# A change to a kernel

A Trainium2 kernel in raw Bass. Each change is traced through the code before it is run; then its result is given, and at the end why.

## The inputs

The reference program's inputs, by name, type and shape:

~~~text
x: float32 [8, 128, 256]
ctx_2048: float32 [8, 128, 256]
L0_xattn_Wh: float32 [2, 128, 128]
L0_xattn_wg_w: float32 [256, 256]
L0_xattn_wo_w: float32 [256, 256]
L0_xattn_gn_gamma: float32 [256]
L0_xattn_gn_beta: float32 [256]
L0_ffn_weight: float32 [256, 256]
L1_xattn_ln_w: float32 [256]
L1_xattn_ln_b: float32 [256]
L1_xattn_wq: float32 [2048, 256]
L1_xattn_wq_scale: float32 []
L1_xattn_q_in_scale: float32 [256]
L1_xattn_wqx: float32 [2048, 256]
L1_xattn_wqx_scale: float32 []
L1_xattn_qx_in_scale: float32 [256]
L1_xattn_wk: float32 [1024, 256]
L1_xattn_wk_scale: float32 []
L1_xattn_k_in_scale: float32 [256]
L1_xattn_wv: float32 [1024, 256]
L1_xattn_wv_scale: float32 []
L1_xattn_v_in_scale: float32 [256]
L1_xattn_w_kv_x: float32 [2048, 256]
L1_xattn_qln_w: float32 [128]
L1_xattn_qln_b: float32 [128]
L1_xattn_kln_w: float32 [128]
L1_xattn_kln_b: float32 [128]
L1_xattn_qxln_w: float32 [128]
L1_xattn_qxln_b: float32 [128]
L1_xattn_kxln_w: float32 [128]
L1_xattn_kxln_b: float32 [128]
L1_xattn_wproj: float32 [256, 4096]
L1_xattn_proj_w_scale: float32 []
L1_xattn_proj_in_scale: float32 []
L1_xattn_proj_smooth: float32 [4096]
L1_ffn_gate_w: float32 [16, 256]
L1_ffn_w1: bfloat16 [16, 176, 256]
L1_ffn_w2: bfloat16 [16, 256, 176]
L1_ffn_w3: bfloat16 [16, 176, 256]
L1_ffn_sw1: bfloat16 [352, 256]
L1_ffn_sw2: bfloat16 [256, 352]
L1_ffn_sw3: bfloat16 [352, 256]
~~~

## The kernel

This version passes the check below. Parts that the changes do not touch are left out, as marked.

~~~python
from contextlib import ExitStack
import concourse.bass as bass
from concourse import mybir
P = 128
F32 = mybir.dt.float32
F32R = mybir.dt.float32r
BF16 = mybir.dt.bfloat16
I16 = mybir.dt.int16
I32 = mybir.dt.int32
ALU = mybir.AluOpType
ACT = mybir.ActivationFunctionType
AX = mybir.AxisListType.X
FP8_MAX = 448.0
FP8_MIN_NORMAL = 2.0 ** -6
MAGIC_F32 = 1.5 * 2.0 ** 20
MAGIC_BF16 = 1.5 * 2.0 ** 4
SEMAPHORES = """
x_loaded ctx_loaded l0w_loaded ffnw_loaded ident_zero consts_ready gn_loaded ln_loaded out_stored
# ... lines 19 to 32 stand in the diff
    NB, S, D = x.shape
    KB = D // P
    H = Wh.shape[0]
    T = NB * S
    NCH = w_all.shape[1] // 512
# ... lines 38 to 40 left out
    CB = wprojT.shape[0] // P
# ... lines 42 to 45 left out
    assert S == P and D == 256 and H == KB and CB == 32
    with ExitStack() as ctx:
        sem = {n: ctx.enter_context(nc.semaphore(n)) for n in SEMAPHORES}
        def sb(name, shape, dt=F32, where=ctx):
            return where.enter_context(nc.sbuf_tensor(name, shape, dt))
        x_tok = sb("x_tok", [P, NB, D])
        ident = sb("ident", [P, P])
        nhalf = sb("nhalf", [P, 8])
        small = sb("small", [P, 512])
        with ExitStack() as a:
# ... lines 56 to 80 stand in the diff
            qkT = sb("qkT", [P, 2, 6, P], where=a)
            prob = sb("prob", [P, 2, 4, P], where=a)
            pTs = sb("pTs", [P, 4, P], where=a)
            yb = sb("yb", [P, 512], BF16, a)
            ym = sb("ym", [P, 512], BF16, a)
            zq = sb("zq", [P, 2, 4, P], BF16, a)
            xn1 = sb("xn1", [P, D], where=a)
            lnT = sb("lnT", [P, KB, P], where=a)
# ... lines 89 to 91 left out
            ctile = sb("ctile", [P, KB, P], where=a)
        with ExitStack() as m:
# ... lines 94 to 106 left out
        bank = [ctx.enter_context(nc.psum_tensor(f"bank{i}", [P, 512], F32)) for i in range(8)]
# ... lines 108 to 119 left out
        mv = cols(48, NB, 2)
        rstd = cols(64, NB)
        amax = cols(72, 16)
        amr = cols(88, 16)
        am4 = cols(104, 16)
# ... lines 125 to 129 left out
        insc = cols(404, KB, 4)
        wsc = cols(140, 4)
        wrow = cols(144, KB, 4)
        rsin = cols(152, 4, KB)
        lnwb = cols(412, 2, KB)
        qlnt = cols(416, 4, 2)
        smt = cols(424, CB)
        rsm = cols(204, CB)
        pjs = cols(236, 2)
        pjp = cols(238, 1)
        wmean = cols(240, 2, 8)
# ... lines 141 to 149 left out
        var8 = cols(330, NB)
# ... lines 151 to 157 left out
        wmean2 = cols(364, 2, 8)
        wkm = cols(380, KB, 16)
        stage_loaded = [sem["stage0_loaded"], sem["stage1_loaded"], sem["stage2_loaded"], sem["stage3_loaded"]]
        experts_loaded = [sem["experts0_loaded"], sem["experts1_loaded"], sem["experts2_loaded"]]
        def after(e, s, n):
            if not isinstance(n, int) or n > 0:
                e.wait_ge(s, n)
        def bc(ap, shape):
# ... lines 166 to 171 stand in the diff
        @block.sync
        def _(sp):
            sp.dma_start(x_tok[:], x.rearrange("b s d -> s b d")).then_inc(sem["x_loaded"], 16)
            sp.dma_start(ctx_all[:], ctxT.rearrange("(k p) t -> p k t", p=P)).then_inc(sem["ctx_loaded"], 16)
            sp.dma_start(wl0[:, 0, :, 0:P], Wh.rearrange("h d e -> d h e")).then_inc(sem["l0w_loaded"], 16)
            sp.dma_start(wl0[:, 1], wg.rearrange("(k p) n -> p k n", p=P)).then_inc(sem["l0w_loaded"], 16)
            sp.dma_start(wl0[:, 2], wo.rearrange("(k p) n -> p k n", p=P)).then_inc(sem["l0w_loaded"], 16)
            sp.dma_start(decay[:], decayT.rearrange("h t s -> t h s")).then_inc(sem["l0w_loaded"], 16)
            sp.dma_start(gb[:, 0], gamma.rearrange("(a n) -> a n", a=1).to_broadcast([P, D])).then_inc(sem["gn_loaded"], 16)
            sp.dma_start(gb[:, 1], beta.rearrange("(a n) -> a n", a=1).to_broadcast([P, D])).then_inc(sem["gn_loaded"], 16)
            sp.dma_start(ffw[:].rearrange("p (k o) q -> p k (o q)", k=KB),
                         ffn_wT.rearrange("(k p) n -> p k n", p=P)).then_inc(sem["ffnw_loaded"], 16)
            sp.dma_start(vectors, channel_vectors).then_inc(sem["ln_loaded"], 16)
            sp.dma_start(wsc, w_scales.rearrange("(a v) -> a v", a=1).to_broadcast([P, 4])).then_inc(sem["ln_loaded"], 16)
            sp.dma_start(pjs, proj_scales.rearrange("(a v) -> a v", a=1).to_broadcast([P, 2])).then_inc(sem["ln_loaded"], 16)
            w_v = w_all.rearrange("(k p) (c n) -> p c k n", p=P, n=512)
# ... lines 188 to 203 stand in the diff
                sp.wait_ge(sem["kv_mm"], b * UN)
                sp.dma_start(ctile[:], c_v[:, :, bass.ds(b * P, P)]).then_inc(sem["ctile_loaded"], 16)
            with sp.Fori(0, NB) as b:
                sp.wait_ge(sem["out_ready"], b + 1)
                sp.dma_start(out.rearrange("b s d -> s b d")[:, bass.ds(b, 1), :], x_tok[:, bass.ds(b, 1), :]).then_inc(sem["out_stored"], 16)
            sp.wait_ge(sem["out_stored"], 16 * NB)
        @block.gpsimd
        def _(pool):
# ... lines 212 to 216 left out
            pool.wait_ge(sem["consts_ready"], 2)
            def power(dst, src, n, ready, count, done):
                pool.wait_ge(ready, count)
                pool.tensor_tensor(dst, src, nhalf[:, 0:n], ALU.pow).then_inc(done, 1)
# ... lines 221 to 234 stand in the diff
                power(nrs[:, 1:2], nvr[:, 1:2], 1, sem["n2_var"], nb1, sem["n2_rstd"])
            def input_y(b1, versions):
                pool.wait_ge(sem["lnT_saved"], KB * b1)
                after(pool, sem["xq_cross_done"], b1 - 1)
                for v in versions:
                    pool.tensor_tensor(n_yb[:, v].rearrange("p (k t) -> p k t", k=KB), lnT[:],
                                       rsin[:, v].unsqueeze(2).to_broadcast([P, KB, P]), ALU.mult).then_inc(sem["n_y"], 1)
            def finish_xq_self(b1):
                pool.wait_ge(sem["n_sum"], b1)
                after(pool, sem["kv_mm"], (b1 - 1) * UN - 1)
                for v in (0, 2, 3):
                    pool.tensor_tensor(xq[:, v].rearrange("p k t -> p (k t)"), n_yb[:, v], n_mg[:, v], ALU.subtract)\
                        .then_inc(sem["xq_self_done"], 1)
            def finish_xq_cross(b1):
                after(pool, sem["kv_mm"], (b1 - 1) * UN)
# ... lines 250 to 259 left out
                                   ALU.mult).then_inc(sem["p_done"], 1)
# ... lines 261 to 283 left out
            pool.wait_ge(sem["kv_mm"], NB * UN)
            pool.dma_start(gw[:], gate_wT.rearrange("(k p) e -> p k e", p=P)).then_inc(sem["g_loaded"], 16)
# ... lines 286 to 294 left out
            power(mrs, mvr, 1, sem["m_var"], 1, sem["m_rstd"])
            with pool.Fori(1, NB) as b:
                power(mrs, mvr, 1, sem["m_var"], b + 1, sem["m_rstd"])
        @block.tensor
        def _(pe):
# ... lines 300 to 318 left out
            for b in range(NB):
                pe.wait_ge(sem["xn_done"], b + 1)
                after(pe, sem["xnT_saved"], b - 1)
                transposed_pair(bank[b % 2], xn[:, b]).then_inc(sem["xnT_mm"], 1)
            pe.wait_ge(sem["kt_saved"], 4)
            for j in range(4):
                half, h = j // 2, j % 2
                pe.wait_ge(sem["xnT_saved"], 4 * half + 4)
                after(pe, sem["qt_saved"], j - 1)
                pe.matmul(bank[2 + j % 2][:, :], wl0[:, 0, h, 0:P], xnT[:, h, half * 512:(half + 1) * 512],
                          start=True, stop=True).then_inc(sem["qt_mm"], 1)
            pe.wait_ge(sem["qt_saved"], 4)
            for h in range(H):
                for b in range(NB):
# ... lines 333 to 338 stand in the diff
                half, h = j // 2, j % 2
# ... lines 340 to 351 stand in the diff
                    after(pe, sem["wyT_saved"], b - 1)
                    transposed_pair(bank[b % 2], xn[:, b]).then_inc(sem["wyT_mm"], 1)
                if b >= 1:
                    c = b - 1
                    pe.wait_ge(sem["wyT_saved"], c + 1)
                    if c >= 2:
                        pe.wait_ge(sem["x1_done"], c - 1)
                    else:
                        pe.wait_ge(sem["o_saved"], 4)
                    for k in range(KB):
                        mm = pe.matmul(bank[4 + c % 2][:, 0:D], xnT[:, k, c * P:(c + 1) * P], wl0[:, 2, k],
                                       start=(k == 0), stop=(k == KB - 1))
# ... lines 364 to 372 stand in the diff
                    c = b - 1
                    pe.wait_ge(sem["xdT_saved"], c + 1)
                    after(pe, sem["f_bf"], c - 1)
                    for k in range(KB):
                        mm = pe.matmul(bank[2 + c % 2][:, 0:D], xnT[:, k, c * P:(c + 1) * P],
                                       ffw[:, 2 * k:2 * k + 2], start=(k == 0), stop=(k == KB - 1))
                    mm.then_inc(sem["f_mm"], 1)
            pe.wait_ge(sem["w_lo"], NCH)
            pe.wait_ge(sem["kvx_done"], KB)
            pe.wait_ge(sem["pj_l"], CB // 4)
            pe.wait_ge(sem["f_bf"], NB)
            pe.wait_ge(sem["xdT_saved"], NB)
            def norm_transpose(b1):
                pe.wait_ge(sem["n2_norm"], b1)
                after(pe, sem["lnT_saved"], KB * (b1 - 1))
                for k in range(KB):
                    mm = pe.transpose(pTk[:, 256 + k * P:256 + (k + 1) * P], xn1[:, k * P:(k + 1) * P], ident[:])
                mm.then_inc(sem["lnT_mm"], 1)
            def project(n, s, b):
                g, cross = s // 2, s % 2
                if s == 0:
                    pe.wait_ge(sem["xq_self_done"], 3 * b + 1)
                if s == 1:
                    pe.wait_ge(sem["xq_cross_done"], b + 1)
                after(pe, sem["qn_done"], n)
                ver = 1 if cross else 0
# ... lines 399 to 401 left out
                mm.then_inc(sem["q_mm"], 1)
                if s == 0:
                    pe.wait_ge(sem["xq_self_done"], 3 * b + 3)
                after(pe, sem["kn_done"], n)
                after(pe, sem["v_saved"], n)
                if s == 1:
                    pe.wait_ge(sem["ctile_loaded"], (b + 1) * 16)
# ... lines 409 to 418 left out
                mm.then_inc(sem["kv_mm"], 1)
            def transpose_qk(n, s):
                pe.wait_ge(sem["qn_done"], n + 1)
                pe.wait_ge(sem["kn_done"], n + 1)
                after(pe, sem["kT_saved"], n)
# ... lines 424 to 426 left out
                mm.then_inc(sem["t_mm"], 1)
            def scores(n, s):
                pe.wait_ge(sem["kT_saved"], n + 1)
                after(pe, sem["exp_done"], n)
                for h in range(4):
                    mm = pe.matmul(pS[:, h * P:(h + 1) * P], qkT[:, s % 2, h], qkT[:, s % 2, 4 + h // 2], start=True, stop=True)
                mm.then_inc(sem["s_mm"], 1)
            def transpose_p(n, s):
                pe.wait_ge(sem["p_done"], n + 1)
                after(pe, sem["pT_saved"], n)
                for h in range(4):
                    mm = pe.transpose(pPT[:, h * P:(h + 1) * P], prob[:, s % 2, h], ident[:])
                mm.then_inc(sem["pt_mm"], 1)
            def values(n, s):
                pe.wait_ge(sem["pT_saved"], n + 1)
                pe.wait_ge(sem["v_saved"], n + 1)
                after(pe, sem["y_out"], n)
# ... lines 444 to 446 left out
                mm.then_inc(sem["o_mm2"], 1)
            def out_proj(n, s, b):
                pe.wait_ge(sem["z_done"], n + 1)
                if s == 0:
                    after(pe, sem["x3_done"], b)
# ... lines 452 to 457 left out
                mm.then_inc(sem["r_mm"], 1)
# ... lines 459 to 474 left out
                    pe.wait_ge(sem["lnT_saved"], KB * (b + 2))
# ... lines 476 to 478 left out
            pe.wait_ge(sem["lnT_saved"], KB)
# ... lines 480 to 486 left out
            pe.wait_ge(sem["x3_done"], NB)
            pe.wait_ge(sem["g_loaded"], 16)
            pa, pb2, ph, pacc, pmix = bank[0:2], bank[2:4], bank[4:6], bank[6], bank[7]
            def gate_and_transpose(b):
                pe.wait_ge(sem["m_norm"], b + 1)
                after(pe, sem["g_exp"], b)
                for k in range(KB):
                    mm = pe.transpose(pmix[:, k * P:(k + 1) * P], mn[:, k * P:(k + 1) * P], ident[:])
                mm.then_inc(sem["mT_mm"], 1)
                pe.wait_ge(sem["mT_saved"], b + 1)
                for k in range(KB):
                    mm = pe.matmul(pmix[:, 256:256 + NE], mT[:, k], gw[:, k], start=(k == 0), stop=(k == KB - 1))
                mm.then_inc(sem["g_mm"], 1)
            def up(n, p, b):
                if p == 0:
                    pe.wait_ge(sem["mT_lo"], b + 1)
                    pe.wait_ge(sem["mT_hi"], b + 1)
# ... lines 504 to 506 left out
                for ab, o, done in ((0, pa, sem["up_a"]), (1, pb2, sem["up_b"])):
# ... lines 508 to 518 left out
                mm.then_inc(sem["hT_mm"], 1)
# ... lines 520 to 529 left out
                mm.then_inc(sem["down_mm"], 1)
# ... lines 531 to 552 left out
        def _(act):
            copy = nc.scalar.activation
            for j in range(4):
                h, half = j // 2, j % 2
                act.wait_ge(sem["kt_mm"], j + 1)
                copy(KT[:, h, half * 512:(half + 1) * 512], bank[2 + j % 2][:, :], ACT.Copy).then_inc(sem["kt_saved"], 1)
            for j in range(4):
# ... lines 560 to 609 stand in the diff
                for k in range(KB):
                    copy(lnT[:, k], pTk[:, 256 + k * P:256 + (k + 1) * P], ACT.Identity,
                         scale=lnwb[:, 0, k:k + 1], bias=lnwb[:, 1, k:k + 1]).then_inc(sem["lnT_saved"], 1)
            def squares(n, s):
                after(act, sem["ssq_k"], n)
                act.wait_ge(sem["q_mm"], n + 1)
                copy(sq[:, 0:4], pQ[:, :].rearrange("p (h n) -> p h n", n=P), ACT.Square).then_inc(sem["sq_q"], 1)
                act.wait_ge(sem["kv_mm"], n + 1)
                copy(sq[:, 4:6], pKV[:, 0:256].rearrange("p (h n) -> p h n", n=P), ACT.Square).then_inc(sem["sq_k"], 1)
            def save_v(n, s):
                after(act, sem["o_mm2"], n - 3)
                copy(vv[:, s % 4], pKV[:, 256:512], ACT.Copy).then_inc(sem["v_saved"], 1)
            def save_qkT(n, s):
                act.wait_ge(sem["t_mm"], n + 1)
                after(act, sem["s_mm"], n - 1)
                v = 2 * (s % 2)
                copy(qkT[:, s % 2, 0:4], pTq[:, :].rearrange("p (h n) -> p h n", n=P), ACT.Identity,
                     scale=qlnt[:, v, 0:1], bias=qlnt[:, v, 1:2])
                copy(qkT[:, s % 2, 4:6], pTk[:, 0:256].rearrange("p (h n) -> p h n", n=P), ACT.Identity,
                     scale=qlnt[:, v + 1, 0:1], bias=qlnt[:, v + 1, 1:2]).then_inc(sem["kT_saved"], 1)
            def exps(n, s):
                act.wait_ge(sem["negmax_done"], n + 1)
                after(act, sem["pt_mm"], n - 1)
# ... lines 633 to 635 left out
                mm.then_inc(sem["exp_done"], 1)
            def save_pT(n, s):
                act.wait_ge(sem["pt_mm"], n + 1)
                after(act, sem["o_mm2"], n)
                copy(pTs[:], pPT[:, :].rearrange("p (h n) -> p h n", n=P), ACT.Copy).then_inc(sem["pT_saved"], 1)
# ... lines 641 to 663 left out
            act.wait_ge(sem["x3_done"], NB)
            def m_prepare(b):
                act.wait_ge(sem["mT_mm"], b + 1)
                after(act, sem["g_mm"], b)
                after(act, sem["mT_lo"], b)
                copy(mT[:], pmix[:, 0:256].rearrange("p (k t) -> p k t", k=KB), ACT.Copy).then_inc(sem["mT_saved"], 1)
                act.wait_ge(sem["g_mm"], b + 1)
                after(act, sem["g_sig"], b)
                copy(gt[:, 0, 0:NE], pmix[:, 256:256 + NE], ACT.Exp, scale=-1.0).then_inc(sem["g_exp"], 1)
            def split_x(b):
                act.wait_ge(sem["mT_saved"], b + 1)
                after(act, sem["up_b"], b * PAIRS)
                copy(mTh[:], mT[:], ACT.Copy).then_inc(sem["mT_hi"], 1)
            def silu(n, p):
                back = {0: 1, 1: 3}.get(p, 2)
                act.wait_ge(sem["up_a"], n + 1)
# ... lines 680 to 683 left out
                act.wait_ge(sem["hT_mm"], n + 1)
                after(act, sem["down_mm"], n - back + 1)
# ... lines 686 to 706 left out
        def _(dve):
            V = nc.vector
            def done(ins, s, n):
                ins.then_inc(s, 1)
# ... lines 711 to 817 stand in the diff
                carry_wait()
                done(V.bn_aggr(nmv[:, 0], nst[:, 0]), sem["n_stats"], 2 * b1)
                V.tensor_scalar(nvr[:, 0:1], nmv[:, 0, 1:2], 1e-5, None, ALU.add).then_inc(sem["n_var"], 1)
            def normalise_x2(b, b1):
                dve.wait_ge(sem["n_rstd"], b1)
                after(dve, sem["lnT_mm"], b1 - 1)
                done(V.tensor_scalar(xn1[:], tile_of(b), nmv[:, 0, 0:1], nrs[:, 0:1], ALU.subtract, ALU.mult), sem["n_norm"], b1)
                done(V.bn_stats(nst[:, 1], xn1[:]), sem["n2_stats"], 2 * b1 - 1)
                carry_wait()
                done(V.bn_aggr(nmv[:, 1], nst[:, 1]), sem["n2_stats"], 2 * b1)
                V.tensor_scalar(nvr[:, 1:2], nmv[:, 1, 1:2], 1e-5, None, ALU.add).then_inc(sem["n2_var"], 1)
            def normalise_x3(b1):
                dve.wait_ge(sem["n2_rstd"], b1)
                V.tensor_scalar(xn1[:], xn1[:], nmv[:, 1, 0:1], nrs[:, 1:2], ALU.subtract, ALU.mult).then_inc(sem["n2_norm"], 1)
            def quantise_x(b1):
                dve.wait_ge(sem["n_y"], 4 * b1)
# ... lines 834 to 836 left out
                V.tensor_tensor(n_yb[:], n_yb[:], n_mg[:], ALU.add).then_inc(sem["n_sum"], 1)
            def variances(n, s):
                dve.wait_ge(sem["sq_q"], n + 1)
# ... lines 840 to 846 left out
                after(dve, sem["t_mm"], n)
                r = rst[:, s % 2]
                V.tensor_tensor(qn[:, 0:4], pQ[:, :].rearrange("p (h n) -> p h n", n=P),
                                r[:, 0:4].unsqueeze(2).to_broadcast([P, 4, P]), ALU.mult).then_inc(sem["qn_done"], 1)
                dve.wait_ge(sem["rstd_k"], n + 1)
                dve.wait_ge(sem["v_saved"], n + 1)
                V.tensor_tensor(qn[:, 4:6], pKV[:, 0:256].rearrange("p (h n) -> p h n", n=P),
                                r[:, 4:6].unsqueeze(2).to_broadcast([P, 2, P]), ALU.mult).then_inc(sem["kn_done"], 1)
            def row_max(n, s):
                dve.wait_ge(sem["s_mm"], n + 1)
                done(V.tensor_reduce(mxs[:, s % 2], pS[:, :].rearrange("p (h n) -> p h n", n=P), AX, ALU.max), sem["max_done"], n + 1)
                V.tensor_scalar(nmx[:, s % 2], mxs[:, s % 2], -SCALE, None, ALU.mult).then_inc(sem["negmax_done"], 1)
            def invert_sum(n, s):
                dve.wait_ge(sem["exp_done"], n + 1)
# ... lines 861 to 863 left out
                dve.wait_ge(sem["o_mm2"], n + 1)
                V.tensor_tensor(yb[:].rearrange("p (h n) -> p h n", n=P), pO[:, :].rearrange("p (h n) -> p h n", n=P),
                                rsm[:, c0:c0 + 4].unsqueeze(2).to_broadcast([P, 4, P]), ALU.mult).then_inc(sem["y_out"], 1)
            def finish_quantise(n, s):
                y, z = yb[:], zq[:, s % 2].rearrange("p j t -> p (j t)")
                dve.wait_ge(sem["y_out"], n + 1)
# ... lines 870 to 873 left out
                after(dve, sem["r_mm"], n - 1)
                V.tensor_tensor(z, y, ym[:], ALU.subtract).then_inc(sem["z_done"], 1)
# ... lines 876 to 1000 left out
def kernel(**inputs):
# ... lines 1002 to 1007 left out
    NB, S, D = x.shape
    H = g["L0_xattn_Wh"].shape[0]
# ... lines 1010 to 1012 left out
    decay = np.where(expo[None] <= 0, gam[:, None, None] ** expo[None], np.float32(0.0)).astype(np.float32)
    decay = (decay / np.sqrt(decay.sum(axis=-1))[:, None, :]).astype(np.float32)
# ... lines 1015 to 1049 left out
~~~

## The check

Each version is built for the chip and then run in the instruction-level simulator with its race detector on. The run must end, and the outputs must be finite and agree with the reference within bounds. A version can fail by a data race, a semaphore race, a deadlock, NaN or inf, wrong values, a read of memory that it has not written, or a refusal by the build. The simulator fills memory that was never written with NaN and refuses most reads of bytes that still belong to an earlier tile.

## Change 1, to the kernel above

~~~diff
--- before.py
+++ after.py
@@ -19,14 +19,14 @@
 a_stats a_var a_rstd xn_done kt_mm kt_saved v_mm v_saved0 xnT_mm xnT_saved qt_mm qt_saved at_mm
 at_tmp at_done o_mm o_saved o_stats o_var o_rstd w_mm wy_done wyT_mm wyT_saved l0_mm x1_done f_stats
 f_var f_rstd xd_done xdT_mm xdT_saved f_mm f_bf x2_done w_amax w_all wd_done stage0_loaded
-stage1_loaded stage2_loaded stage3_loaded w_mean w_mscaled w_centred w_hi w_lo tab_done kvx_loaded
-kvx_mean kvx_scaled kvx_done pj_h pj_r pj_m pj_l n_stats n_var n_rstd n_norm n2_stats n2_var n2_rstd
-n2_norm lnT_mm lnT_saved n_y ctile_loaded q_mm kv_mm t_mm s_mm pt_mm o_mm2 r_mm sq_q v_saved exp_done
-pT_saved qn_done kn_done kT_saved max_done negmax_done p_done y_out z_done x3_done g_loaded m_stats
-m_var m_rstd m_norm mT_mm mT_saved mT_hi mT_lo g_mm g_exp g_one g_sig g_dw up_a up_b hT_mm down_mm
+stage1_loaded stage2_loaded stage3_loaded w_mean w_centred w_hi w_lo tab_done kvx_loaded kvx_mean
+kvx_done pj_h pj_r pj_m pj_l n_stats n_var n_rstd n_norm n2_stats n2_var n2_rstd n2_norm lnT_mm
+lnT_saved n_y ctile_loaded q_mm kv_mm t_mm s_mm pt_mm o_mm2 r_mm sq_q v_saved exp_done pT_saved
+qn_done kn_done kT_saved max_done negmax_done p_done y_out z_done x3_done g_loaded m_stats m_var
+m_rstd m_norm mT_mm mT_saved mT_hi mT_lo g_mm g_exp g_one g_sig g_dw up_a up_b hT_mm down_mm
 silu_done h_done hT_hi hT_lo out_ready g_step n_step wd_step xd_step y_step y_step0 rinv_done var_q
 rstd_q var_k rstd_k ssq_k sq_k ssq_q experts0_loaded experts1_loaded experts2_loaded xq_cross_done
-n_sum xq_self_done
+n_sum xq_self_done w_scaled amr_ready xs_done xr_done w_sum y_done amax_step kvx_sum
 """.split()
 def build(nc, x, ctxT, Wh, wg, wo, gamma, beta, decayT, ffn_wT, channel_vectors, w_all, w_scales,
           w_kvxT, wprojT, proj_scales, gate_wT, w13T, w2T, out):
@@ -56,25 +56,24 @@
             w_hi = sb("w_hi", [P, NCH, KB, 512], F32R, a)
             w_lo = sb("w_lo", [P, NCH, KB, 512], F32R, a)
             with ExitStack() as l0:
-                xn = sb("xn", [P, NB, D], where=l0)
-                xnT = sb("xnT", [P, KB, T], where=l0)
                 ctx_all = sb("ctx_all", [P, KB, T], where=l0)
                 QT = sb("QT", [P, H, T], where=l0)
                 KT = sb("KT", [P, H, T], where=l0)
                 V0 = sb("V0", [P, H, NB, P], where=l0)
+                decay = sb("decay", [P, H, P], where=l0)
+                AT = sb("AT", [P, 2, H, P], where=l0)
+                sb("rest_of_wpj", [P, 3328], where=l0)
                 O0 = sb("O0", [P, NB, H, P], where=l0)
                 wl0 = sb("wl0", [P, 3, KB, D], where=l0)
                 gb = sb("gb", [P, 2, D], where=l0)
-                decay = sb("decay", [P, H, P], where=l0)
-                AT = sb("AT", [P, 2, H, P], where=l0)
+                stage = sb("stage", [P, 4, 1024], where=l0)
+                xn = sb("xn", [P, NB, D], where=l0)
+                xnT = sb("xnT", [P, KB, T], where=l0)
                 ffw = sb("ffw", [P, 4, P], where=l0)
                 ffm = sb("ffm", [P, 4, P], where=l0)
                 fbf = sb("fbf", [P, 2, D], BF16, where=l0)
+            wpj = sb("wpj", [P, 3, CB, D], BF16, a)
             wkvx = sb("wkvx", [P, KB, 2048], where=a)
-            wpj = sb("wpj", [P, 3, CB, D], BF16, a)
-            with ExitStack() as st:
-                sb("beyond_l0", [P, 2304], where=st)
-                stage = sb("stage", [P, 4, 1024], where=st)
             qn = sb("qn", [P, 6, P], where=a)
             sq = sb("sq", [P, 6, P], where=a)
             vv = sb("vv", [P, 4, 256], where=a)
@@ -166,6 +165,8 @@
             return ap.to_broadcast(shape)
         def tile_of(b):
             return x_tok[:].rearrange("p b d -> p (b d)")[:, bass.ds(b * D, D)]
+        def W_of(b):
+            return bank[(2, 3, 7, 6)[b // 2]][:, (b % 2) * D:(b % 2 + 1) * D]
         def quantised_row(t):
             return t.unsqueeze(2).to_broadcast([P, t.shape[1], P])
         block = ctx.enter_context(nc.Block())
@@ -188,16 +189,18 @@
             for c in range(NCH):
                 after(sp, sem["w_lo"], c - 3)
                 sp.dma_start(stage[:, c % 4].rearrange("p (k n) -> p k n", k=KB), w_v[:, c]).then_inc(stage_loaded[c % 4], 16)
-            sp.wait_ge(sem["x2_done"], NB)
-            sp.dma_start(wkvx[:], w_kvxT.rearrange("(k p) n -> p k n", p=P)).then_inc(sem["kvx_loaded"], 16)
             pj_v = wprojT.rearrange("(g c p) n -> p g c n", p=P, c=4)
             for g in range(CB // 4):
                 if g < 4:
                     sp.wait_ge(sem["w_lo"], NCH - 3 + g)
                 else:
                     sp.wait_ge(sem["pj_l"], g - 3)
+                if g == 6:
+                    sp.wait_ge(sem["l0_mm"], NB)
+                    sp.wait_ge(sem["wy_done"], NB)
+                    sp.dma_start(wkvx[:], w_kvxT.rearrange("(k p) n -> p k n", p=P)).then_inc(sem["kvx_loaded"], 16)
                 sp.dma_start(stage[:, g % 4].rearrange("p (c n) -> p c n", c=4), pj_v[:, g]).then_inc(stage_loaded[g % 4], 16)
-            sp.wait_ge(sem["pj_l"], CB // 4)
+            sp.wait_ge(sem["x2_done"], NB)
             c_v = ctxT.rearrange("(k p) t -> p k t", p=P)
             sp.dma_start(ctile[:], c_v[:, :, 0:P]).then_inc(sem["ctile_loaded"], 16)
             with sp.Fori(1, NB) as b:
@@ -221,14 +224,52 @@
             power(rstd, var8, NB, sem["a_var"], 1, sem["a_rstd"])
             pool.wait_ge(sem["w_amax"], 1)
             pool.partition_all_reduce(wmx, wmax, P, bass.bass_isa.ReduceOp.max).then_inc(sem["w_all"], 1)
-            power(rstd, var8, NB, sem["o_var"], 1, sem["o_rstd"])
-            power(rstd, var8, NB, sem["f_var"], 1, sem["f_rstd"])
-            for c in range(NCH - 2):
-                pool.wait_ge(stage_loaded[c % 4], 16 * (c // 4 + 1))
-                pool.wait_ge(sem["w_mscaled"], c + 1)
+            def centre(c):
+                pool.wait_ge(sem["w_mean"], c + 1)
                 v = stage[:, c % 4].rearrange("p (h n) -> p h n", n=P)
                 pool.tensor_tensor(v, v, wmean2[:, c % 2].unsqueeze(2).to_broadcast([P, 8, P]),
                                    ALU.subtract).then_inc(sem["w_centred"], 1)
+            def rest(c):
+                pool.wait_ge(sem["w_hi"], c + 1)
+                pool.tensor_tensor(w_lo[:, c].rearrange("p k n -> p (k n)"), stage[:, c % 4],
+                                   w_hi[:, c].rearrange("p k n -> p (k n)").bitcast(F32), ALU.subtract).then_inc(sem["w_lo"], 1)
+            def proj_rest(g):
+                src = stage[:, g % 4].rearrange("p (c n) -> p c n", c=4)
+                pool.wait_ge(sem["pj_h"], g + 1)
+                pool.tensor_tensor(src, src, wpj[:, 0, 4 * g:4 * g + 4], ALU.subtract).then_inc(sem["pj_r"], 1)
+            def proj_last(g):
+                src = stage[:, g % 4].rearrange("p (c n) -> p c n", c=4)
+                pool.wait_ge(sem["pj_m"], g + 1)
+                pool.tensor_tensor(wpj[:, 2, 4 * g:4 * g + 4], src, wpj[:, 1, 4 * g:4 * g + 4], ALU.subtract).then_inc(sem["pj_l"], 1)
+            def half_power(h):
+                a = slice(NB // 2 * h, NB // 2 * (h + 1))
+                power(rstd[:, a], var8[:, a], NB // 2, sem["o_var"], h + 1, sem["o_rstd"])
+            def pair_power(q):
+                a = slice(2 * q, 2 * q + 2)
+                power(rstd[:, a], var8[:, a], 2, sem["f_var"], q + 1, sem["f_rstd"])
+            centre(0)
+            for c in range(1, 6):
+                centre(c)
+                rest(c - 1)
+            half_power(0)
+            half_power(1)
+            for c in range(6, 10):
+                centre(c)
+                rest(c - 1)
+            for c in range(9, NCH):
+                rest(c)
+            pair_power(0)
+            proj_rest(0)
+            for g in range(1, CB // 4):
+                proj_rest(g)
+                proj_last(g - 1)
+                if g < 4:
+                    pair_power(g)
+            proj_last(CB // 4 - 1)
+            for k in range(KB):
+                pool.wait_ge(sem["kvx_mean"], k + 1)
+                wk = wkvx[:, k, 0:1024].rearrange("p (h n) -> p h n", n=P)
+                pool.tensor_tensor(wk, wk, wkm[:, k, 8:16].unsqueeze(2).to_broadcast([P, 8, P]), ALU.subtract).then_inc(sem["kvx_done"], 1)
             def norm_power(nb1):
                 power(nrs[:, 0:1], nvr[:, 0:1], 1, sem["n_var"], nb1, sem["n_rstd"])
             def norm2_power(nb1):
@@ -333,6 +374,12 @@
                     mm = pe.matmul(bank[6][:, h * P:(h + 1) * P], KT[:, h, b * P:(b + 1) * P],
                                    QT[:, h, b * P:(b + 1) * P], start=(b == 0), stop=(b == NB - 1))
             mm.then_inc(sem["at_mm"], 1)
+            def gates(b):
+                for k in range(KB):
+                    mm = pe.matmul(W_of(b), xnT[:, k, b * P:(b + 1) * P], wl0[:, 1, k], start=(k == 0), stop=(k == KB - 1))
+                mm.then_inc(sem["w_mm"], 1)
+            for b in range(2):
+                gates(b)
             pe.wait_ge(sem["at_done"], 1)
             pe.wait_ge(sem["v_saved0"], 4)
             for j in range(4):
@@ -340,12 +387,10 @@
                 after(pe, sem["o_saved"], j - 1)
                 pe.matmul(bank[4 + j % 2][:, :], AT[:, 1, h], V0[:, h, 4 * half:4 * half + 4, :],
                           start=True, stop=True).then_inc(sem["o_mm"], 1)
-            for b in range(NB):
-                after(pe, sem["wy_done"], b - 1)
-                for k in range(KB):
-                    mm = pe.matmul(bank[2 + b % 2][:, 0:D], xnT[:, k, b * P:(b + 1) * P], wl0[:, 1, k],
-                                   start=(k == 0), stop=(k == KB - 1))
-                mm.then_inc(sem["w_mm"], 1)
+            for b in range(2, NB):
+                if b == 6:
+                    pe.wait_ge(sem["at_tmp"], 1)
+                gates(b)
             for b in range(NB + 1):
                 if b < NB:
                     pe.wait_ge(sem["wy_done"], b + 1)
@@ -364,9 +409,10 @@
                     mm.then_inc(sem["l0_mm"], 1)
             pe.wait_ge(sem["wd_done"], 1)
             pe.wait_ge(sem["wyT_saved"], NB)
+            pe.wait_ge(sem["wy_done"], NB)
             for b in range(NB + 1):
                 if b < NB:
-                    pe.wait_ge(sem["xd_done"], 1)
+                    pe.wait_ge(sem["xd_done"], b // 2 + 1)
                     after(pe, sem["xdT_saved"], b - 1)
                     transposed_pair(bank[b % 2], xn[:, b]).then_inc(sem["xdT_mm"], 1)
                 if b >= 1:
@@ -560,50 +606,80 @@
                 act.wait_ge(sem["v_mm"], j + 1)
                 copy(V0[:, :, 2 * j:2 * j + 2, :].rearrange("p h b e -> p b h e"),
                      bank[4 + j % 2][:, :].rearrange("p (b h e) -> p b h e", b=2, h=2), ACT.Copy).then_inc(sem["v_saved0"], 1)
-            def saved_transposes(mm, done):
-                for b in range(NB):
-                    act.wait_ge(mm, b + 1)
-                    copy(xnT[:, :, b * P:(b + 1) * P], bank[b % 2][:, 0:D].rearrange("p (k t) -> p k t", k=KB),
-                         ACT.Copy).then_inc(done, 1)
-            saved_transposes(sem["xnT_mm"], sem["xnT_saved"])
+            def leading(c):
+                if c < NCH - 2:
+                    act.wait_ge(sem["w_centred"], c + 1)
+                else:
+                    act.wait_ge(sem["w_scaled"], c + 1)
+                copy(w_hi[:, c].rearrange("p k n -> p (k n)"), stage[:, c % 4], ACT.Copy).then_inc(sem["w_hi"], 1)
+            def proj_part(g, i):
+                if i == 0:
+                    act.wait_ge(stage_loaded[g % 4], 16 * (NCH // 4 + g // 4 + 1))
+                    after(act, sem["o_mm"], 4)
+                else:
+                    act.wait_ge(sem["pj_r"], g + 1)
+                copy(wpj[:, i, 4 * g:4 * g + 4], stage[:, g % 4].rearrange("p (c n) -> p c n", c=4), ACT.Copy)\
+                    .then_inc(sem[("pj_h", "pj_m")[i]], 1)
+            def save_transpose(b, mm, done):
+                act.wait_ge(mm, b + 1)
+                copy(xnT[:, :, b * P:(b + 1) * P], bank[b % 2][:, 0:D].rearrange("p (k t) -> p k t", k=KB),
+                     ACT.Copy).then_inc(done, 1)
+            for b in range(NB):
+                save_transpose(b, sem["xnT_mm"], sem["xnT_saved"])
+            leading(0)
+            leading(1)
             for j in range(4):
                 half, h = j // 2, j % 2
                 act.wait_ge(sem["qt_mm"], j + 1)
                 copy(QT[:, h, half * 512:(half + 1) * 512], bank[2 + j % 2][:, :], ACT.Copy).then_inc(sem["qt_saved"], 1)
+            leading(2)
+            leading(3)
             for j in range(4):
                 half, h = j // 2, j % 2
                 act.wait_ge(sem["o_mm"], j + 1)
                 copy(O0[:, 4 * half:4 * half + 4, h, :], bank[4 + j % 2][:, :].rearrange("p (b e) -> p b e", b=4),
                      ACT.Copy).then_inc(sem["o_saved"], 1)
+            for c in range(4, 7):
+                leading(c)
             act.wait_ge(sem["w_mm"], NB)
-            saved_transposes(sem["wyT_mm"], sem["wyT_saved"])
-            act.wait_ge(sem["l0_mm"], NB)
-            for b in range(NB + 1):
-                if b < NB:
-                    act.wait_ge(sem["xdT_mm"], b + 1)
-                    copy(xnT[:, :, b * P:(b + 1) * P], bank[b % 2][:, 0:D].rearrange("p (k t) -> p k t", k=KB),
-                         ACT.Copy).then_inc(sem["xdT_saved"], 1)
-                if b >= 1:
-                    c = b - 1
+            for b in range(NB):
+                save_transpose(b, sem["wyT_mm"], sem["wyT_saved"])
+            for c in range(7, NCH):
+                leading(c)
+            def scale_blocks(q, ready, factor, done):
+                act.wait_ge(ready, q + 1)
+                for i in range(4):
+                    v = xn[:, 2 * q + i // KB, (i % KB) * P:(i % KB + 1) * P]
+                    mm = copy(v, v, ACT.Copy, scale=factor[:, 4 * q + i:4 * q + i + 1])
+                mm.then_inc(done, 1)
+            def save_xd(q):
+                for b in (2 * q, 2 * q + 1):
+                    act.wait_ge(sem["l0_mm"], b + 1)
+                    save_transpose(b, sem["xdT_mm"], sem["xdT_saved"])
+            def round_result(q):
+                for c in (2 * q, 2 * q + 1):
                     act.wait_ge(sem["f_mm"], c + 1)
                     after(act, sem["x2_done"], c - 1)
                     copy(fbf[:, c % 2], bank[2 + c % 2][:, 0:D], ACT.Copy).then_inc(sem["f_bf"], 1)
-            act.wait_ge(sem["tab_done"], 1)
-            for c in range(NCH):
-                if c < NCH - 2:
-                    act.wait_ge(sem["w_centred"], c + 1)
-                else:
-                    act.wait_ge(stage_loaded[c % 4], 16 * (c // 4 + 1))
-                ver = 0 if c < 4 else 1 if c < 8 else 2 if c < 10 else 3
-                for k in range(KB):
-                    copy(w_hi[:, c, k], stage[:, c % 4, k * 512:(k + 1) * 512], ACT.Copy,
-                         scale=wrow[:, k, ver:ver + 1]).then_inc(sem["w_hi"], 1)
-            for g in range(CB // 4):
-                act.wait_ge(stage_loaded[g % 4], 16 * (NCH // 4 + g // 4 + 1))
-                src = stage[:, g % 4].rearrange("p (c n) -> p c n", c=4)
-                copy(wpj[:, 0, 4 * g:4 * g + 4], src, ACT.Copy).then_inc(sem["pj_h"], 1)
-                act.wait_ge(sem["pj_r"], g + 1)
-                copy(wpj[:, 1, 4 * g:4 * g + 4], src, ACT.Copy).then_inc(sem["pj_m"], 1)
+            proj_part(0, 0)
+            for t in range(4 + 3):
+                if t < 4:
+                    scale_blocks(t, sem["amr_ready"], amr, sem["xs_done"])
+                if 1 <= t < 5:
+                    scale_blocks(t - 1, sem["xr_done"], am4, sem["xd_done"])
+                if 2 <= t < 6:
+                    save_xd(t - 2)
+                if 3 <= t:
+                    round_result(t - 3)
+                if t < 4:
+                    proj_part(2 * t, 1)
+                    for g in (2 * t + 1, 2 * t + 2):
+                        if g < CB // 4:
+                            proj_part(g, 0)
+                            if g == 2 * t + 1:
+                                proj_part(g, 1)
+            act.wait_ge(sem["pj_l"], CB // 4)
+            act.wait_ge(sem["x2_done"], NB)
             def norm_affine(b1):
                 act.wait_ge(sem["lnT_mm"], b1)
                 after(act, sem["n_y"], 4 * (b1 - 1))
@@ -711,107 +787,131 @@
                 dve.wait_ge(s, n)
             def carry_wait():
                 V.memset(scratch, 0.0)
-            def statistics(src, s_stats, s_var, eps):
-                for b in range(NB):
+            def statistics(src, a, s_stats, n, s_var, eps):
+                for b in a:
                     mm = V.bn_stats(stats[:, b], src[:, b])
-                done(mm, s_stats, 1)
-                for b in range(NB):
+                done(mm, s_stats, n + 1)
+                for b in a:
                     mm = V.bn_aggr(mv[:, b], stats[:, b])
-                done(mm, s_stats, 2)
-                V.tensor_scalar(var8, mv[:, :, 1], eps, None, ALU.add).then_inc(s_var, 1)
+                done(mm, s_stats, n + 2)
+                V.tensor_scalar(var8[:, a[0]:a[-1] + 1], mv[:, a[0]:a[-1] + 1, 1], eps, None, ALU.add).then_inc(s_var, 1)
+            def scaled(c):
+                dve.wait_ge(stage_loaded[c % 4], 16 * (c // 4 + 1))
+                ver = 0 if c < 4 else 1 if c < 8 else 2 if c < 10 else 3
+                for k in range(KB):
+                    v = stage[:, c % 4, k * 512:(k + 1) * 512]
+                    mm = V.tensor_scalar(v, v, wrow[:, k, ver:ver + 1], None, ALU.mult)
+                mm.then_inc(sem["w_scaled"], 1)
+                if c < NCH - 2:
+                    dve.wait_ge(sem["w_scaled"], c + 1)
+                    after(dve, sem["w_centred"], c - 1)
+                    done(V.tensor_reduce(wmean[:, c % 2], stage[:, c % 4].rearrange("p (h n) -> p h n", n=P), AX, ALU.add), sem["w_sum"], c + 1)
+                    V.tensor_scalar(wmean2[:, c % 2], wmean[:, c % 2], 1.0 / P, None, ALU.mult).then_inc(sem["w_mean"], 1)
             dve.wait_ge(sem["x_loaded"], 16)
-            statistics(x_tok, sem["a_stats"], sem["a_var"], 1e-5)
+            statistics(x_tok, range(NB), sem["a_stats"], 0, sem["a_var"], 1e-5)
             dve.wait_ge(sem["ffnw_loaded"], 16)
             V.tensor_reduce(wmax, ffw[:], AX, ALU.max, apply_absolute_value=True).then_inc(sem["w_amax"], 1)
+            dve.wait_ge(sem["ln_loaded"], 16 * 3)
+            V.tensor_tensor(wrow, insc, wsc.unsqueeze(1).to_broadcast([P, KB, 4]), ALU.mult)
+            V.reciprocal(rsin, insc.rearrange("p k v -> p v k"))
+            V.reciprocal(rsm, smt)
+            done(V.tensor_tensor(pjp, pjs[:, 0:1], pjs[:, 1:2], ALU.mult), sem["tab_done"], 1)
             dve.wait_ge(sem["a_rstd"], 1)
             for b in range(NB):
                 V.tensor_scalar(xn[:, b], x_tok[:, b], mv[:, b, 0:1], rstd[:, b:b + 1], ALU.subtract, ALU.mult).then_inc(sem["xn_done"], 1)
+            scaled(0)
+            scaled(1)
             dve.wait_ge(sem["w_all"], 1)
             done(V.tensor_scalar(wmx, wmx, 1e-4, None, ALU.max), sem["wd_step"], 1)
             done(V.reciprocal(wrc, wmx), sem["wd_step"], 2)
             done(V.tensor_scalar(wrc, wrc, FP8_MAX, None, ALU.mult), sem["wd_step"], 3)
             done(V.tensor_scalar(wmx, wmx, 1.0 / FP8_MAX, None, ALU.mult), sem["wd_step"], 4)
             done(V.tensor_tensor(ffw[:], ffw[:], quantised_row(wrc), ALU.mult), sem["wd_step"], 5)
+            scaled(2)
             done(V.tensor_scalar(ffm[:].bitcast(I32), ffw[:].bitcast(I32), 0x7F800000, None, ALU.bitwise_and), sem["wd_step"], 6)
             done(V.tensor_scalar(ffm[:], ffm[:], FP8_MIN_NORMAL, MAGIC_F32, ALU.max, ALU.mult), sem["wd_step"], 7)
             done(V.tensor_tensor(ffw[:], ffw[:], ffm[:], ALU.add), sem["wd_step"], 8)
+            scaled(3)
             done(V.tensor_tensor(ffw[:], ffw[:], ffm[:], ALU.subtract), sem["wd_step"], 9)
             V.tensor_tensor(ffw[:], ffw[:], quantised_row(wmx), ALU.mult).then_inc(sem["wd_done"], 1)
-            dve.wait_ge(sem["ln_loaded"], 16 * 3)
-            V.tensor_tensor(wrow, insc, wsc.unsqueeze(1).to_broadcast([P, KB, 4]), ALU.mult)
-            V.reciprocal(rsin, insc.rearrange("p k v -> p v k"))
-            V.reciprocal(rsm, smt)
-            V.tensor_tensor(pjp, pjs[:, 0:1], pjs[:, 1:2], ALU.mult).then_inc(sem["tab_done"], 1)
             dve.wait_ge(sem["at_mm"], 1)
             done(V.scalar_tensor_tensor(AT[:, 0], bank[6][:, 0:256].rearrange("p (h s) -> p h s", h=H), SCALE, decay[:],
                                         ALU.mult, ALU.mult), sem["at_tmp"], 1)
             done(V.scalar_tensor_tensor(AT[:, 1], AT[:, 0], -1.0, AT[:, 0], ALU.mult, ALU.max), sem["at_tmp"], 2)
             V.tensor_scalar(AT[:, 1], AT[:, 1], 1.0, None, ALU.max).then_inc(sem["at_done"], 1)
-            dve.wait_ge(sem["o_saved"], 4)
+            for c in range(4, 6):
+                scaled(c)
             O_rows = O0[:].rearrange("p b h e -> p b (h e)")
-            statistics(O_rows, sem["o_stats"], sem["o_var"], 1e-3)
-            dve.wait_ge(sem["o_rstd"], 1)
-            for b in range(NB):
-                mm = V.tensor_scalar(O_rows[:, b], O_rows[:, b], mv[:, b, 0:1], rstd[:, b:b + 1], ALU.subtract, ALU.mult)
-            done(mm, sem["y_step0"], 1)
+            halves = [range(NB // 2), range(NB // 2, NB)]
+            for i, a in enumerate(halves):
+                dve.wait_ge(sem["o_saved"], 2 * i + 2)
+                statistics(O_rows, a, sem["o_stats"], 2 * i, sem["o_var"], 1e-3)
             dve.wait_ge(sem["gn_loaded"], 32)
-            done(V.tensor_tensor(O_rows, O_rows, gb[:, 0].unsqueeze(1).to_broadcast([P, NB, D]), ALU.mult), sem["y_step0"], 2)
-            done(V.tensor_tensor(O_rows, O_rows, gb[:, 1].unsqueeze(1).to_broadcast([P, NB, D]), ALU.add), sem["y_step0"], 3)
+            for i, a in enumerate(halves):
+                for b in a:
+                    mm = V.scalar_tensor_tensor(O_rows[:, b], O_rows[:, b], mv[:, b, 0:1], gb[:, 0], ALU.subtract, ALU.mult)
+                mm.then_inc(sem["y_step0"], 1)
+            for i, a in enumerate(halves):
+                dve.wait_ge(sem["o_rstd"], i + 1)
+                dve.wait_ge(sem["y_step0"], 2)
+                for b in a:
+                    mm = V.scalar_tensor_tensor(O_rows[:, b], O_rows[:, b], rstd[:, b:b + 1], gb[:, 1], ALU.mult, ALU.add)
+                mm.then_inc(sem["y_done"], 1)
+            dve.wait_ge(sem["y_done"], 2)
             dve.wait_ge(sem["xnT_mm"], NB)
             for b in range(NB):
-                dve.wait_ge(sem["w_mm"], b + 1)
-                V.scalar_tensor_tensor(xn[:, b], bank[2 + b % 2][:, 0:D], 0.0, O_rows[:, b], ALU.max, ALU.mult).then_inc(sem["wy_done"], 1)
-            for b in range(NB):
-                dve.wait_ge(sem["l0_mm"], b + 1)
-                V.tensor_tensor(x_tok[:, b], bank[4 + b % 2][:, 0:D], x_tok[:, b], ALU.add).then_inc(sem["x1_done"], 1)
-            dve.wait_ge(sem["x1_done"], NB)
-            statistics(x_tok, sem["f_stats"], sem["f_var"], 1e-5)
-            dve.wait_ge(sem["f_rstd"], 1)
-            for b in range(NB):
-                mm = V.tensor_scalar(xn[:, b], x_tok[:, b], mv[:, b, 0:1], rstd[:, b:b + 1], ALU.subtract, ALU.mult)
-            done(mm, sem["xd_step"], 1)
-            blocks = xn[:].rearrange("p b (k n) -> p (b k) n", k=KB)
-            Mg = O0[:].rearrange("p b h e -> p (b h) e")
-            done(V.tensor_reduce(amax, blocks, AX, ALU.max, apply_absolute_value=True), sem["xd_step"], 2)
-            done(V.tensor_scalar(amax, amax, 1e-4, None, ALU.max), sem["xd_step"], 3)
-            done(V.reciprocal(amr, amax), sem["xd_step"], 4)
-            done(V.tensor_scalar(amr, amr, FP8_MAX, None, ALU.mult), sem["xd_step"], 5)
-            V.tensor_scalar(am4, amax, 1.0 / FP8_MAX, None, ALU.mult)
-            done(V.tensor_tensor(blocks, blocks, quantised_row(amr), ALU.mult), sem["xd_step"], 6)
-            done(V.tensor_scalar(Mg.bitcast(I32), blocks.bitcast(I32), 0x7F800000, None, ALU.bitwise_and), sem["xd_step"], 7)
-            done(V.tensor_scalar(Mg, Mg, FP8_MIN_NORMAL, MAGIC_F32, ALU.max, ALU.mult), sem["xd_step"], 8)
-            done(V.tensor_tensor(blocks, blocks, Mg, ALU.add), sem["xd_step"], 9)
-            done(V.tensor_tensor(blocks, blocks, Mg, ALU.subtract), sem["xd_step"], 10)
-            V.tensor_tensor(blocks, blocks, quantised_row(am4), ALU.mult).then_inc(sem["xd_done"], 1)
-            for b in range(NB):
+                dve.wait_ge(sem["w_mm"], b // 2 * 2 + 2)
+                V.scalar_tensor_tensor(xn[:, b], W_of(b), 0.0, O_rows[:, b], ALU.max, ALU.mult).then_inc(sem["wy_done"], 1)
+            for c in range(6, 10):
+                scaled(c)
+            def add_first(q):
+                for b in (2 * q, 2 * q + 1):
+                    dve.wait_ge(sem["l0_mm"], b + 1)
+                    V.tensor_tensor(x_tok[:, b], bank[4 + b % 2][:, 0:D], x_tok[:, b], ALU.add).then_inc(sem["x1_done"], 1)
+                dve.wait_ge(sem["x1_done"], 2 * q + 2)
+                statistics(x_tok, (2 * q, 2 * q + 1), sem["f_stats"], 2 * q, sem["f_var"], 1e-5)
+            Mg = ffm[:]
+            def blocks_of(q):
+                return xn[:, 2 * q:2 * q + 2].rearrange("p b (k n) -> p (b k) n", k=KB)
+            def greatest(q):
+                dve.wait_ge(sem["f_rstd"], q + 1)
+                for b in (2 * q, 2 * q + 1):
+                    mm = V.tensor_scalar(xn[:, b], x_tok[:, b], mv[:, b, 0:1], rstd[:, b:b + 1], ALU.subtract, ALU.mult)
+                done(mm, sem["amax_step"], 4 * q + 1)
+                a = slice(4 * q, 4 * q + 4)
+                done(V.tensor_reduce(amax[:, a], blocks_of(q), AX, ALU.max, apply_absolute_value=True), sem["amax_step"], 4 * q + 2)
+                done(V.tensor_scalar(amax[:, a], amax[:, a], 1e-4, None, ALU.max), sem["amax_step"], 4 * q + 3)
+                done(V.reciprocal(amr[:, a], amax[:, a]), sem["amax_step"], 4 * q + 4)
+                V.tensor_scalar(amr[:, a], amr[:, a], FP8_MAX, None, ALU.mult)
+                V.tensor_scalar(am4[:, a], amax[:, a], 1.0 / FP8_MAX, None, ALU.mult).then_inc(sem["amr_ready"], 1)
+            def rounded(q):
+                v = blocks_of(q)
+                dve.wait_ge(sem["xs_done"], q + 1)
+                after(dve, sem["xr_done"], q)
+                done(V.tensor_scalar(Mg.bitcast(I32), v.bitcast(I32), 0x7F800000, None, ALU.bitwise_and), sem["xd_step"], 3 * q + 1)
+                done(V.tensor_scalar(Mg, Mg, FP8_MIN_NORMAL, MAGIC_F32, ALU.max, ALU.mult), sem["xd_step"], 3 * q + 2)
+                done(V.tensor_tensor(v, v, Mg, ALU.add), sem["xd_step"], 3 * q + 3)
+                V.tensor_tensor(v, v, Mg, ALU.subtract).then_inc(sem["xr_done"], 1)
+            def add_second(b):
                 dve.wait_ge(sem["f_bf"], b + 1)
                 V.tensor_tensor(x_tok[:, b], fbf[:, b % 2], x_tok[:, b], ALU.add).then_inc(sem["x2_done"], 1)
-            dve.wait_ge(sem["x2_done"], NB)
-            dve.wait_ge(sem["tab_done"], 1)
-            for c in range(NCH):
-                dve.wait_ge(stage_loaded[c % 4], 16 * (c // 4 + 1))
-                ver = 0 if c < 4 else 1 if c < 8 else 2 if c < 10 else 3
-                if c < NCH - 2:
-                    after(dve, sem["w_centred"], c - 1)
-                    done(V.tensor_reduce(wmean[:, c % 2], stage[:, c % 4].rearrange("p (h n) -> p h n", n=P), AX, ALU.add), sem["w_mean"], c + 1)
-                    V.tensor_scalar(wmean2[:, c % 2], wmean[:, c % 2], 1.0 / P, None, ALU.mult).then_inc(sem["w_mscaled"], 1)
-                dve.wait_ge(sem["w_hi"], 2 * (c + 1))
-                for k in range(KB):
-                    mm = V.scalar_tensor_tensor(w_lo[:, c, k], stage[:, c % 4, k * 512:(k + 1) * 512], wrow[:, k, ver:ver + 1],
-                                                w_hi[:, c, k].bitcast(F32), ALU.mult, ALU.subtract)
-                mm.then_inc(sem["w_lo"], 1)
+            for q in range(6):
+                if q < 4:
+                    add_first(q)
+                    if q < 2:
+                        scaled(10 + q)
+                if 1 <= q < 5:
+                    greatest(q - 1)
+                if 2 <= q:
+                    rounded(q - 2)
             dve.wait_ge(sem["kvx_loaded"], 16)
             for k in range(KB):
                 wk = wkvx[:, k, 0:1024].rearrange("p (h n) -> p h n", n=P)
-                done(V.tensor_reduce(wkm[:, k, 0:8], wk, AX, ALU.add), sem["kvx_mean"], k + 1)
-                done(V.tensor_scalar(wkm[:, k, 8:16], wkm[:, k, 0:8], 1.0 / P, None, ALU.mult), sem["kvx_scaled"], k + 1)
-                V.tensor_tensor(wk, wk, wkm[:, k, 8:16].unsqueeze(2).to_broadcast([P, 8, P]), ALU.subtract).then_inc(sem["kvx_done"], 1)
-            for g in range(CB // 4):
-                src = stage[:, g % 4].rearrange("p (c n) -> p c n", c=4)
-                dve.wait_ge(sem["pj_h"], g + 1)
-                V.tensor_tensor(src, src, wpj[:, 0, 4 * g:4 * g + 4], ALU.subtract).then_inc(sem["pj_r"], 1)
-                dve.wait_ge(sem["pj_m"], g + 1)
-                V.tensor_tensor(wpj[:, 2, 4 * g:4 * g + 4], src, wpj[:, 1, 4 * g:4 * g + 4], ALU.subtract).then_inc(sem["pj_l"], 1)
+                done(V.tensor_reduce(wkm[:, k, 0:8], wk, AX, ALU.add), sem["kvx_sum"], k + 1)
+                V.tensor_scalar(wkm[:, k, 8:16], wkm[:, k, 0:8], 1.0 / P, None, ALU.mult).then_inc(sem["kvx_mean"], 1)
+            for b in range(NB):
+                add_second(b)
+            dve.wait_ge(sem["x2_done"], NB)
             dve.wait_ge(sem["pj_l"], CB // 4)
             def normalise_x1(b, b1):
                 done(V.bn_stats(nst[:, 0], tile_of(b)), sem["n_stats"], 2 * b1 - 1)
~~~

### Trace

1. Hunks in order.
 - Names: `w_mscaled`, `kvx_scaled` go; `w_scaled amr_ready xs_done xr_done w_sum y_done amax_step kvx_sum` arrive.
 - Layout: l0 is reordered, with `wpj` then `wkvx` over it and `stage` inside it.
 - `W_of`: banks 2, 3, 7, 6, in halves.
 - SP: `wkvx` load moves to g == 6; the `pj_l` wait before ctile goes.
 - Pool: `centre`, `rest`, `proj_rest`, `proj_last`, split powers, kvx subtraction.
 - PE: gates split 2 + 6 with an `at_tmp` wait; `xd_done` per pair; one more `wy_done` wait.
 - ACT: `leading`, `proj_part`, `scale_blocks` interleaved.
 - DVE: `scaled`, halved O statistics, paired FFN quantisation.

2. Layout, in floats from the l0 base. ctx_all, QT, KT, V0 take 8192, decay 256, AT 512, rest_of_wpj 3328: 12288. `wpj` is 3·32·256 bf16 = 12288 floats. O0 2048 + wl0 1536 + gb 512 = 4096 = `wkvx`. Then stage 4096, xn 2048, xnT 2048, ffw 512, ffm 512, fbf 256: l0 ends at 25856.

3. Space. c < 10 means `NCH - 2`, so NCH = 12; w_hi and w_lo take 24576 floats. x_tok 2048, ident 128, nhalf 8, small 512. Total 53128 floats = 212512 bytes. The Trainium skill's SBUF page gives 224 KiB less 16 KiB scratch, 212992 bytes. It fits by a few hundred bytes. The post-l0 tiles start at 16384 as before.

4. Does `wpj` overwrite live data? `proj_part(g,0)` has `after(act, sem["o_mm"], 4)`. On PE, o_mm 4 follows the K, V, Q and score matmuls, and the TensorE page has matmuls completing in program order. decay and AT are used by DVE before `at_done`, which PE waited for. Part 1 follows on ACT, part 2 follows `pj_m`. Ordered.

5. Does `wkvx` overwrite O0, wl0 or gb early? SP waits `l0_mm` NB (last wl0 reader) and `wy_done` NB (last O0 reader, after the gb uses). Ordered.

6. Later tiles over stage, xn, xnT. qn, sq and vv occupy 16384..18944, inside stage. ACT and DVE both wait `pj_l` 8 and `x2_done` NB. ctile lies past lnT, at least 7168 floats beyond 16384, so beyond stage's 4096. Its SP wait on `x2_done` NB covers xnT, ffw, ffm and fbf, whose readers all precede the last add. The dropped `pj_l` wait leaves no gap.

7. Stage slot trip, c = 4, slot 0. The load waits w_lo 1. `scaled(4)` waits 32, multiplies in place, waits w_scaled 5, reduces, waits w_sum 5, then increments w_mean. `centre` waits w_mean 5, `leading` w_centred 5, `rest` w_hi 5. wmean2 slot 0 was read by centre(2), covered by w_centred 3. c = 11: `leading` waits w_scaled 12, with no centring. g = 0: the load waits w_lo 9, so c = 8 is finished; the ACT wait is 64, the fourth load of slot 0. g = 4 waits pj_l 1. wrow is ready through `done(... "tab_done", 1)` on the last of the in-order DVE table instructions. Scaling each partition before the mean leaves the centred product the same.

8. PSUM. Banks 2 and 3 are freed by qt_saved 4. Bank 6 held scores; b == 6 waits at_tmp 1, DVE's read. Bank 7 has no earlier printed user; the opening PE lines are omitted. Can the second `start` in a bank damage the first half? The PSUM page says it clears bits, not data, and the first group is closed. Can DVE read beside a PE write? Its wait is `b // 2 * 2 + 2`, so both halves are finished. f_mm reuses banks 2 and 3 after wy_done 8. Gates read wl0[:,1] after at_mm, whose DVE consumer reads decay with no wait for its load, so the shared four-DMA count was likely awaited earlier on PE.

9. xnT and xn. ACT overwrites xnT after w_mm 8; `save_xd` waits l0_mm b+1. DVE overwrites xn after xnT_mm 8, and in `greatest` after l0_mm of the pair.

10. Statistics. Each half waits o_saved 2 or 4, whose copies j = 0,1 fill b 0..3. o_stats runs 1,2 then 3,4; var8 and rstd slices are disjoint. `(O-mean)*gamma` then `*rstd+beta` is the old expression. y_step0 2 and y_done 2 gate the dependent passes. f_stats runs 2q+1, 2q+2.

11. Quantisation pair q. amr_ready follows amr and am4 on DVE; ACT scales, xs_done q+1; DVE rounds with ffm as `Mg` ([P,4,P] matches four blocks), xd_step 3q+1..3q+3, xr_done; ACT rescales, xd_done q+1. PE waits `b // 2 + 1`. ffm's weight use ended on the same engine, at wd_step 9.

12. Deadlock, first part. rest(4) needs leading(4), which follows the O saves; these need at_done, which DVE reaches after scaled(3). scaled(3) needs only w_centred 2. half_power follows rest(4), with o_var supplied after scaled(5), which needs w_lo 2 and w_centred 4. centre(5) and rest(4) need nothing from y. Clear.

13. Deadlock, middle. leading(6) needs scaled(6), after the wy loop; ACT reaches it before any wyT save. scaled(9) needs w_lo 6 and w_centred 8: rest(5), centre(7). scaled(10) needs w_lo 7, hence leading(6). scaled(11) needs w_lo 8, hence leading(7), behind all eight wyT saves. PE issues transpose 7 at b = 7 before c = 6 waits x1_done 5; c = 5 needed x1_done 4, given by add_first(1), already done. This closes.

14. Deadlock, last part. greatest(0) needs pair_power(0), after rest(11), available. pair_power(1) needs proj_rest(1) and pj_m 1, both from ACT t = 0 with amr_ready 1. pair_power(3) needs pj_m 3 from t = 1, and f_var 4. save_xd(1) needs transposes 2 and 3, issued before c = 2 waits f_bf 1. round_result(1) needs x2_done 1, after kvx_loaded; SP's g = 6 needs pj_l 3 and l0_mm 8, both reached. g = 7 needs pj_l 4, given at Pool g = 4.

15. Kvx: kvx_sum orders the reduce, kvx_mean orders Pool, kvx_done reaches 2 for PE. wkm (380..411) touches insc (404..411), but insc was read for the tables long before.

16. Legality: new Pool operands are all SBUF, none PSUM. `w_lo` is an F32R output on Pool; the Trainium skill does not say anything against it. `Copy` with a per-partition scale was in the passing code.

17. Weighing: no fault is found. The riskiest access is the stage slot recycling that feeds `scaled(11)`, closed by PE issuing transpose 7 ahead of the `x1_done` wait; next is `wpj` over the l0 tiles, closed by `after(act, sem["o_mm"], 4)`. Residual doubt lies in the narrow SBUF margin and the F32R output. The forecast is a pass.

Verdict before the run: it passes the check (chance of passing: 83 in 100).

### Result

The version passed the check.

## Why change 1 passed

A near version deadlocked:

~~~text
DeadlockException: Deadlock detected!
simulate(): machine quiescent with 39 timeline(s) still parked — deadlock:
  core 0 I-200: parked on SemWait { wait: SyncWait { sync_type: semaphore, id: 153, ant_name: Some("w_hi"), wait_mode: sem_ge_imm, wait_value: Some(11), wait_reg: None }, receive_overhead_ns: 35 }
  core 0 I-2864: parked on SemWait { wait: SyncWait { sync_type: semaphore, id: 238, ant_name: Some("w_scaled"), wait_mode: sem_ge_imm, wait_value: Some(11), wait_reg: None }, receive_overhead_ns: 8 }
[cut]
~~~

From that version to this one:

~~~diff
--- before.py
+++ after.py
@@ -196,5 +196,5 @@
                 else:
                     sp.wait_ge(sem["pj_l"], g - 3)
-                if g == 4:
+                if g == 6:
                     sp.wait_ge(sem["l0_mm"], NB)
                     sp.wait_ge(sem["wy_done"], NB)
@@ -259,12 +259,12 @@
             for c in range(9, NCH):
                 rest(c)
+            pair_power(0)
             proj_rest(0)
             for g in range(1, CB // 4):
                 proj_rest(g)
                 proj_last(g - 1)
-                if g % 2 == 0:
-                    pair_power(g // 2 - 1)
+                if g < 4:
+                    pair_power(g)
             proj_last(CB // 4 - 1)
-            pair_power(3)
             for k in range(KB):
                 pool.wait_ge(sem["kvx_mean"], k + 1)
@@ -863,5 +863,5 @@
                 dve.wait_ge(sem["w_mm"], b // 2 * 2 + 2)
                 V.scalar_tensor_tensor(xn[:, b], W_of(b), 0.0, O_rows[:, b], ALU.max, ALU.mult).then_inc(sem["wy_done"], 1)
-            for c in range(6, 8):
+            for c in range(6, 10):
                 scaled(c)
             def add_first(q):
@@ -899,5 +899,6 @@
                 if q < 4:
                     add_first(q)
-                    scaled(8 + q)
+                    if q < 2:
+                        scaled(10 + q)
                 if 1 <= q < 5:
                     greatest(q - 1)
~~~

The weakest place is one wait ring over three engines. DVE's `greatest(0)` waits `f_rstd` 1. On Pool, `pair_power(0)` gives it only after `rest(10)` and `rest(11)`. These wait `w_hi` 11 and 12, so ACT's `leading(10)` and `leading(11)` need `w_scaled` 11 and 12 from DVE.

In the near version DVE ran `scaled(8 + q)`: `scaled(8)` at q = 0, `scaled(9)` at q = 1, then `greatest(0)`. `scaled(10)` stood at q = 2, behind the blocked `greatest(0)`. The message shows two sides: a wait for `w_hi` 11 (Pool, `rest(10)`) and one for `w_scaled` 11 (ACT, `leading(10)`). DVE's wait is in the cut part, but the code gives it.

Here `for c in range(6, 10)` and `scaled(10 + q)` under `if q < 2` put `scaled(11)` before `greatest(0)`.

A second ring (not run alone) stood in the near version. `pair_power(0)` followed `proj_rest(2)`, whose `pj_h` 3 lies on ACT behind `scale_blocks(0, ...)`, which waits `amr_ready` 1 from `greatest(0)`. Placing `pair_power(0)` before `proj_rest(0)` opens it.

The rule comes from the code: each engine issues its blocking waits in program order, so no wait may need an increment that stands behind it in the ring.

The trace in hindsight. Steps 13 and 14 decide it. Step 13 shows `scaled(11)` needs `w_lo` 8 and `x1_done` 4, nothing from `greatest`; step 14 then takes `rest(11)` as "available" without quoting that `scaled(10 + q)` precedes `greatest(0)`.

Step 12 has one false phrase: `scaled(3)` "needs only w_centred 2". It also waits `stage_loaded[3]` 16 and DVE's own `w_scaled` 4 and `w_sum` 4; none of these closes a ring.

The sums recount: 53128 floats, 212512 bytes, a few hundred spare.

Step 8's bank 7 history and wl0 load count rest on left-out lines; step 3 sums only the l0 path. The pass settles that the build accepts the space and the F32R output of Pool; nothing was run on a chip.

To carry over. When work is interleaved over several in-order engines, follow each wait to its increment and list what stands before that increment on its engine; here, check that the last `scaled` call precedes the first wait whose Pool producer follows `rest(11)`.
